# A change to a kernel

A Trainium2 kernel in raw Bass. Each change is traced through the code before it is run; then its result is given, and at the end why.

## The inputs

From the reference program:

~~~python
kernel_name = 'mk_hybrid_d1_jaxref_r4_f2c84c'
~~~

The reference program's inputs, by name, type and shape:

~~~text
L0_attn_a_X: float32 [4, 2048, 256]
L0_attn_a_q_proj: float32 [256, 256]
L0_attn_a_k_proj: float32 [256, 256]
L0_attn_a_v_proj: float32 [256, 256]
L0_attn_a_o_proj: float32 [256, 256]
L0_attn_b_W_k: float32 [256, 256]
L0_attn_b_W_v: float32 [256, 256]
L0_attn_b_W_c: float32 [256, 256]
L0_attn_b_leaky_key_beta: float32 [1, 16, 1, 1]
L0_attn_b_key_scale: float32 [1, 16, 1, 1]
L0_attn_b_v_coef: float32 [1, 16, 1, 1]
L0_attn_b_val_scale: float32 [1, 16, 1, 1]
L0_ffn_W_r: float32 [256, 256]
L0_ffn_W_k: float32 [256, 256]
L0_ffn_W_v: float32 [256, 256]
L0_ffn_mu_r: float32 [256]
L0_ffn_mu_k: float32 [256]
~~~

## The kernel

This version passes the check below. Parts that the changes do not touch are left out, as marked.

~~~python
from contextlib import ExitStack
import concourse.bass as bass
from concourse import mybir
F32 = mybir.dt.float32
BF16 = mybir.dt.bfloat16
I32 = mybir.dt.int32
ACT = mybir.ActivationFunctionType
ALU = mybir.AluOpType
AX_X = mybir.AxisListType.X
P = 128
B, S, D, H = 4, 2048, 256, 16
DK = D // H
KT = D // P
NT = S // P
CH = 512
NCH = S // CH
TB = CH // P
HG = 4
NHG = H // HG
VW = DK + 1
BL = CH // 32
EPS = 1e-5
NORM_EPS = 1e-10
SCALE = {"A": DK ** -0.5, "B": 1.0}
# ... lines 25 to 33 left out
for _runs, _part in ((K_RUNS, K_PART), (Q_RUNS, Q_PART)):
    assert all(_part[_r:_r + _n] == tuple(range(_p, _p + _n)) for _r, _p, _n in _runs)
# ... lines 36 to 39 left out
ATT = (("A", 0), ("A", 1), ("B", 0), ("B", 1), ("A", 2), ("A", 3), ("B", 2), ("B", 3))
NI = len(ATT) * NHG
def head_group():
    groups, sets = [], []
    for qc in range(NCH):
        d = TB * qc
        for kb in range(d + 1):
            g = len(groups)
            for half in range(2):
                groups.append([[(qc, kb, 2 * half + n, 0, CH, 0)] for n in range(2)])
            sets.append((g + 1, qc, kb, [(g + j // 2, j % 2, j, 0, CH, 0) for j in range(HG)], 2))
        g = len(groups)
        for half in range(2):
            groups.append([[(qc, d + 1, 2 * half + n, P, 3 * P, 0), (qc, d + 3, 2 * half + n, 3 * P, P, 3 * P)]
                           for n in range(2)])
        sets.append((g + 1, qc, d + 1, [(g + j // 2, j % 2, j, P, 3 * P, 0) for j in range(HG)], 0))
        sets.append((g + 1, qc, d + 3, [(g + j // 2, j % 2, j, 3 * P, P, 3 * P) for j in range(HG)], 2))
        g = len(groups)
        groups.append([[(qc, d + 2, 2 * n, 2 * P, 2 * P, 0), (qc, d + 2, 2 * n + 1, 2 * P, 2 * P, 2 * P)]
                       for n in range(2)])
        sets.append((g, qc, d + 2, [(g, j // 2, j, 2 * P, 2 * P, 2 * P * (j % 2)) for j in range(HG)], 1))
    return groups, sets
GROUPS, SETS = head_group()
NG = len(GROUPS)
NTOT = NI * NG
NS_BUF = 3
NP_BUF = 6
AHEAD = NS_BUF
HINT_AHEAD = 12
FRONT = -AHEAD - 1
FIRST_OF = [min(i for i, g in enumerate(GROUPS) if g[0][0][0] == qc) for qc in range(NCH)]
LAST_OF = [max(i for i, g in enumerate(GROUPS) if g[0][0][0] == qc) for qc in range(NCH)]
DIAG_OF = [min(i for i, g in enumerate(GROUPS) if g[0][0][0] == qc and g[0][0][1] == TB * qc) for qc in range(NCH)]
DIAG = [i for i, g in enumerate(GROUPS) if g[0][0][1] >= TB * g[0][0][0]]
KEY_LAST = [max(i for i, g in enumerate(GROUPS) if any(u[1] // TB == c for bk in g for u in bk)) for c in range(NCH)]
MAX_GB = 2
MAX_BUF = NS_BUF
MAX_PIECES = []
for _qb in range(NT):
    _n = _qb // TB + 1
    MAX_PIECES.append((_qb, 0, min(_n, MAX_GB)))
    if _n > MAX_GB:
        MAX_PIECES.append((_qb, MAX_GB, _n - MAX_GB))
NMP = len(MAX_PIECES)
MAX_HALF = sum(1 for _qb, _, _ in MAX_PIECES if _qb < NT // 2)
MAX_TURN = next(_i for _i in range(MAX_HALF + 1, NMP) if _i % MAX_BUF == 0 and MAX_PIECES[_i][2] < MAX_GB)
class Job:
    def __init__(self, kind, b, c, att, t0, off=None):
        self.kind, self.b, self.c, self.att, self.t0 = kind, b, c, att, t0
        self.off = off or OFFSETS[kind]
# ... lines 90 to 96 stand in the diff
T_M = {"load": -10, "o0": 0, "o1": 2, "ln": 3, "t0": 12, "t1": 14, "diff": 13, "shift": 16, "k0": 18, "k1": 20, "r0": 26,
       "r1": 28, "f0": 30, "f1": 32, "out": 34}
T_B = {"lnb": 32, "bt0": 40, "bt1": 46, "bk0": 48, "bk1": 50, "bv0": 52, "bv1": 54, "w": 55, "u": 57, "vt0": 59, "vt1": 61,
# ... lines 100 to 105 stand in the diff
OFFSETS = {"P": T_P, "MA": {**T_M, **T_B}, "MB": T_M}
def job_list():
    def start(k, c):
        return (k * NHG + c) * NG
    jobs = [Job("P", 0, c, 0, -90 + 14 * c, T_P0) for c in range(NCH)]
    for c in range(NCH):
        jobs.append(Job("P", 1, c, 1, start(0, c) + 2, {**T_P1, "load": -59} if c == 0 else T_P1))
    for k, b in ((1, 0), (2, 1), (5, 2), (6, 3)):
        jobs += [Job("MA", b, c, k + 1, start(k, c) + FRONT) for c in range(NCH)]
    for k, b in ((3, 0), (4, 1)):
        for c in range(NCH):
            jobs.append(Job("MB", b, c, k, start(k, c) + FRONT))
# ... lines 118 to 124 stand in the diff
FIRST_SLOT = -110
W_FIRST = (WQ, WK, WV)
W_LATER = (FR, FK, FV, BK, BV, WO, BC)
LAST_SLOT = NTOT + 140
def seg_at(slot):
    if slot < 1:
        return -1
    slot = min(slot, NTOT - 1)
    n, i = divmod(slot, NG)
    done = [qc for qc in range(NCH) if i > FIRST_OF[qc]]
    return n * NCH + len(done) - 1
class Part:
    def __init__(self, n, bank, before, seg):
        self.n, self.bank, self.before, self.seg = n, bank, before, seg
SIDE_BANKS = (4, 5, 6, 7)
def number_parts():
    order = sorted((j.t0 + j.off[name], i, seq, name)
                   for i, j in enumerate(JOBS) for seq, name in enumerate(PE_PARTS[j.kind])
                   if name != "flag" or j.c == NCH - 1)
    filled = {bk: 0 for bk in SIDE_BANKS}
    slots = []
    for n, (slot, i, _, name) in enumerate(order):
        seg = seg_at(slot)
        if slot < 0:
            bank = SIDE_BANKS[n % len(SIDE_BANKS)]
        elif slot >= NTOT:
            bank = 6 + n % 2
        else:
            bank = 7 - seg % 2
        JOBS[i].at[name] = Part(n, bank, filled[bank], seg + 1 if slot >= NTOT else seg)
        filled[bank] += 1
        slots.append((slot, bank))
    return slots
PART_SLOTS = number_parts()
def parts_before(bank, slot):
    return sum(1 for s, bk in PART_SLOTS if bk == bank and s < slot)
def number(kinds, what, of=lambda j: 1):
    n = 0
    for j in JOBS:
        if j.kind in kinds:
            j.at[what] = n
            n += of(j)
    return n
number(("P", "MA", "MB"), "job")
number(("MA", "MB"), "ffn")
number(("MA",), "ma")
number(("P",), "p")
number(("P", "MA"), "chan")
number(("P", "MA"), "unit", lambda j: 4 if j.kind == "P" else 2)
UNIT_STORES = [3 + 3 * (j.kind == "MA" and j.c == 0) for j in JOBS if j.kind != "MB"
               for _ in range(4 if j.kind == "P" else 2)]
NPARTS = 4
LN_ORDER = sorted((j.t0 + off, i, name) for i, j in enumerate(JOBS)
                  for name, off in j.off.items() if name in ("ln", "lnb"))
# ... lines 179 to 184 stand in the diff
    parts = [[next(j, None), j] for j in jobs]
    for slot in range(FIRST_SLOT, LAST_SLOT):
        main(slot)
        for p in parts:
            while p[0] is not None and p[0] <= slot:
                p[0] = next(p[1], None)
    assert all(p[0] is None for p in parts)
def hybrid_kernel(nc, t, out):
    with ExitStack() as ctx:
        def sb(name, shape, dt=F32):
            return ctx.enter_context(nc.sbuf_tensor(name, shape, dt))
        def sem(name):
            return ctx.enter_context(nc.semaphore(name))
        part_a = nc.dram_tensor("part_a", (2, 2, 3 * DK, H, S), BF16, kind="Internal").ap()
        part_b = nc.dram_tensor("part_b", (2, 3 * DK, H, S + 1), BF16, kind="Internal").ap()
        rows_d = nc.dram_tensor("max_rows", (3, HG * CH), BF16, kind="Internal").ap()
        o_d = nc.dram_tensor("o_chan", (2, KT, P, S), F32, kind="Internal").ap()
        x2_d = nc.dram_tensor("x_mid", (B, S, D), F32, kind="Internal").ap()
        wT = sb("wT", [P, 10, KT, D])
        k_st = sb("k_st", [P, HG, S], BF16)
        q_st = sb("q_st", [P, HG, S], BF16)
        v_st = sb("v_st", [P, 2, NT, H, VW])
        probs = sb("probs", [P, NP_BUF, 2 * CH])
        o_norm = sb("o_norm", [P, NCH, BL, 32])
        o_blk = sb("o_blk", [P, 2, CH])
        o_out = sb("o_out", [P, 2, CH])
        o_in = sb("o_in", [P, KT, CH])
        x_buf = sb("x_buf", [P, 2, TB, D])
# ... lines 213 to 244 left out
        n_max = sb("n_max", [P, NCH])
# ... lines 246 to 249 left out
        flags = {"A": sb("flags_a", [1, 2, H + 2 * NHG], I32), "B": sb("flags_b", [1, 1, H + 2 * NHG], I32)}
# ... lines 251 to 276 left out
        s_x = [sem(f"x_loaded{i}") for i in range(2)]
        s_x_out = [sem(f"x_stored{i}") for i in range(2)]
        s_ln = sem("norm_ready")
        s_part = sem("part_in_psum")
# ... lines 281 to 289 left out
        s_o_in = sem("o_chunk_loaded")
# ... lines 291 to 305 left out
        s_k = [sem(f"keys_loaded{c}") for c in range(NCH)]
        s_q = [sem(f"queries_loaded{c}") for c in range(NCH)]
# ... lines 308 to 312 left out
        s_ot = sem("o_channel_major")
# ... lines 314 to 318 left out
        def turned_bank(n, half):
            return 2 * ((n * NG + AHEAD - 1) % NS_BUF) + 1 if half else 1
        def flags_of(k):
            a, b = ATT[k]
            return flags[a][:, b % 2 if a == "A" else 0, :]
        def first_of_instance(slot):
            n, i = divmod(slot + AHEAD, NG)
            return n if i == 0 and 0 <= n < NI else None
        @block.sync
        def _(sp):
# ... lines 329 to 331 left out
            def load_weight(i):
                w = t["weights"][i]
                if i in (WO, BC):
                    for kt in range(KT):
                        for two in range(2):
                            src = w.rearrange("(m p) (k g j e) -> p m k g j e", p=P, k=KT, g=2, j=HG)[:, :, kt, two]
                            dst = w_nat[:, i].rearrange("p m (k j g e) -> p m k j g e", k=KT, j=HG, g=2)[:, :, kt, :, two]
                            for m in range(KT):
                                sp.dma_start(dst[:, m], src[:, m]).then_inc(s_w[i], 16)
                else:
                    sp.dma_start(w_nat[:, i], w.rearrange("(m p) d -> p m d", p=P)).then_inc(s_w[i], 16)
            def load_x(j):
                n = j.at["job"]
                if n >= 2:
                    left = JOBS[n - 2]
                    if left.kind == "P":
                        sp.wait_ge(s_ln, left.at["ln"] + 1)
                    else:
                        sp.wait_ge(s_x_out[n % 2], 16 * x_stores(n - 2))
                if j.kind == "MB":
                    sp.wait_ge(s_x_out[JOB["MA", j.b, j.c].at["job"] % 2], 16 * x_stores(JOB["MA", j.b, j.c].at["job"]))
                src = x2_v if j.kind == "MB" else x_d
                sp.dma_start(x_buf[:, n % 2], src[j.b, j.c]).then_inc(s_x[n % 2], 16)
            def x_stores(n):
                return sum(1 for j in JOBS[n % 2:n + 1:2] if j.kind != "P")
            def p_job(j):
                if j.b or j.c >= 2:
                    yield j.t0 + j.off["load"]
                    load_x(j)
                for i in range(4):
                    yield j.t0 + j.off[f"u{i}"] + j.off["store"]
                    u = j.at["unit"] + i
                    sp.wait_ge(s_low, u + 1)
                    for r in range(3):
                        sp.dma_start(part_a[j.b % 2, i % 2, r * DK:(r + 1) * DK, (i // 2) * 8:(i // 2 + 1) * 8,
                                            j.c * CH:(j.c + 1) * CH].rearrange("e h n -> h e n"),
                                     parts[:, u % NPARTS, r, :]).then_inc(s_store[u % NPARTS], 16)
# ... lines 369 to 374 stand in the diff
                sp.wait_ge(s_x2, 2 * (j.at["ffn"] + 1))
                dst = x2_v if j.kind == "MA" else out_d
                sp.dma_start(dst[j.b, j.c], x_buf[:, n % 2]).then_inc(s_x_out[n % 2], 16)
                if j.kind == "MB":
                    return
                for m in range(KT):
                    yield j.t0 + j.off["store"] + 2 * m
                    u = j.at["unit"] + m
                    sp.wait_ge(s_low, u + 1)
                    for r in range(3):
                        rows = part_b[j.b % 2, r * DK:(r + 1) * DK, m * 8:(m + 1) * 8, :].rearrange("e h n -> h e n")
                        sp.dma_start(rows[:, :, 1 + j.c * CH:1 + (j.c + 1) * CH],
                                     parts[:, u % NPARTS, r, :]).then_inc(s_store[u % NPARTS], 16)
                        if j.c == 0:
                            sp.dma_start(rows[:, :, 0:1], parts[:, u % NPARTS, r, 0:1],
                                         allow_slow_non_contiguous=True).then_inc(s_store[u % NPARTS], 16)
            def load_o(j):
                f = j.at["ffn"]
                if f >= 1:
# ... lines 394 to 399 stand in the diff
                n, qc = divmod(sg, NCH)
                k, hg = divmod(n, NHG)
                i = (k * KT + hg // 2) * NCH + qc
                sp.wait_ge(s_ot, i + 1)
                if k >= 2:
                    last = [j for j in FFN if ATT.index(("A" if j.kind == "MA" else "B", j.b)) == k - 2][-1]
                    sp.wait_ge(s_o_in, 32 * (last.at["ffn"] + 1))
                sp.dma_start(o_d[k % 2, hg // 2, :, qc * CH:(qc + 1) * CH], o_out[:, i % 2, :]).then_inc(s_o_out[i % 2], 16)
            def chunk_stored(k, c):
                a, b = ATT[k]
                j = JOB["P" if a == "A" else "MA", b, c]
                for u in range(j.at["unit"], j.at["unit"] + (4 if a == "A" else 2)):
                    sp.wait_ge(s_store[u % NPARTS], stored(u))
            def load_keys(n, c):
                k, hg = divmod(n, NHG)
                a, b = ATT[k]
                if n >= 1:
                    sp.wait_ge(s_scores, (n - 1) * NG + KEY_LAST[c] + 1)
                if hg == 0:
                    chunk_stored(k, c)
                src = part_a[b % 2, 1] if a == "A" else part_b[b % 2]
                for r, part, rows in K_RUNS:
                    sp.dma_start(k_st[r * DK:(r + rows) * DK, :, c * CH:(c + 1) * CH],
                                 src[part * DK:(part + rows) * DK, hg * HG:(hg + 1) * HG,
                                     c * CH:(c + 1) * CH]).then_inc(s_k[c], 16)
            def load_queries(n, c):
                k, hg = divmod(n, NHG)
                a, b = ATT[k]
                if n >= 1:
                    sp.wait_ge(s_scores, (n - 1) * NG + LAST_OF[c] + 1)
# ... lines 430 to 432 left out
                at = c * CH + (a == "B")
# ... lines 434 to 439 left out
            def place_maxima(n):
                k, hg = divmod(n, NHG)
                if hg == 0 and ATT[k][0] == "A":
                    sp.wait_ge(s_fl, ATT[k][1] + 1)
                if n == ATT.index(("B", 0)) * NHG:
                    sp.wait_ge(s_setup, 1)
                grp = sp.value_load(flags_of(k)[:, H + hg:H + hg + 1])
                with sp.If(grp > 0):
                    for c in range(NCH):
                        sp.wait_ge(s_q[c], 16 * (len(Q_RUNS) + 1) * (n + 1))
                    for j in range(HG):
                        flag = sp.value_load(flags_of(k)[:, hg * HG + j:hg * HG + j + 1])
                        with sp.If(flag > 0):
                            for half in range(2):
                                sp.wait_ge(s_mx["row"], 2 * (n * HG + j) + half + 1)
                                rows = q_st[MROW:KROWS, j, half * (S // 2):(half + 1) * (S // 2)]
                                for r in range(3):
                                    sp.dma_start(rows[r:r + 1].rearrange("o (t q) -> o t q", t=NT // 2),
                                                 m_part[half][r][:, :]).then_inc(s_mx[f"placed{half}"], 16)
                        with sp.Else():
                            sp.sem_inc(s_mx["placed0"], 48)
                            sp.sem_inc(s_mx["placed1"], 48)
                with sp.Else():
                    sp.sem_inc(s_mx["placed0"], 48 * HG)
                    sp.sem_inc(s_mx["placed1"], 48 * HG)
            FFN = [j for j in JOBS if j.kind != "P"]
            loads = {}
            for n in range(NI):
                k, hg = divmod(n, NHG)
                for c in range(NCH):
                    free = [(n - 1) * NG + g[c] - AHEAD + 1 if n else FIRST_SLOT for g in (LAST_OF, KEY_LAST)]
                    j = JOB["P" if ATT[k][0] == "A" else "MA", ATT[k][1], c]
                    there = FIRST_SLOT if hg else j.t0 + (j.off["u3"] + j.off["store"] if j.kind == "P" else j.off["store"] + 2) + 2
                    loads.setdefault(max(free[0], there), []).append((load_queries, n, c))
                    loads.setdefault(max(free[1], there), []).append((load_keys, n, c))
            def main(slot):
                for load, n, c in loads.get(slot, ()):
                    load(n, c)
                n = first_of_instance(slot)
# ... lines 479 to 488 stand in the diff
                         allow_slow_non_contiguous=True).then_inc(s_par, 16)
            sp.dma_start(mu[:, 1, :], t["mu_k"].rearrange("(k p) -> p k", p=P),
                         allow_slow_non_contiguous=True).then_inc(s_par, 16)
            col = "a h b c -> h (a b c)"
            row = "a h b c -> (a b c) h"
            sp.dma_start(head_col[:, 0:1], t["beta"].rearrange(col)).then_inc(s_par, 16)
            sp.dma_start(head_col[:, 1:2], t["v_coef"].rearrange(col)).then_inc(s_par, 16)
            sp.dma_start(head_col[:, 2:3], t["key_scale"].rearrange(col)).then_inc(s_par, 16)
            sp.dma_start(head_row[:, :], t["val_scale"].rearrange(row)).then_inc(s_par, 16)
            load_weight(WO)
            load_weight(BC)
            sp.wait_ge(s_rows_set, 1)
            sp.dma_start(rows_d, q_st[0:3, 0, :]).then_inc(s_rows, 16)
            sp.wait_ge(s_rows, 16)
            interleaved([p_job(j) if j.kind == "P" else m_job(j) for j in JOBS], main)
            for i in range(2):
                sp.wait_ge(s_x_out[i], 16 * sum(1 for j in JOBS[i::2] if j.kind != "P"))
        @block.gpsimd
        def _(pool):
            steps = [0]
            def step(ins):
                steps[0] += 1
                ins.then_inc(s_pool, 1)
            def settle():
                pool.wait_ge(s_pool, steps[0])
            step(pool.memset(ident[:, :], 0.0))
            settle()
            step(pool.affine_select(out=ident[:, :], in_=ident[:, :], compare_op=ALU.not_equal, fill=1.0, base=0,
# ... lines 517 to 558 left out
            def p_job(j):
                if j.c == 0:
                    yield j.t0 + j.off["u0"]
                    if j.att >= 2:
                        pool.wait_ge(s_pv, (j.att - 1) * NHG * NG)
                    pool.memset(v_st[0:1, j.att % 2, 0, :, DK:VW], 1.0).then_inc(s_one, 1)
                for i in range(4):
                    yield j.t0 + j.off[f"u{i}"] + 2
                    low_part(j.at["unit"] + i)
            def m_job(j):
                f = j.at["ffn"]
                yield j.t0 + j.off["diff"]
                earlier = [i for i in JOBS if i.t0 < j.t0]
                if f >= 1:
                    pool.wait_ge(s_part, [i for i in earlier if i.kind != "P"][-1].at["r1"].n + 1)
                if any(i.kind == "P" for i in earlier):
                    pool.wait_ge(s_part, [i for i in earlier if i.kind == "P"][-1].at["n"].n + 1)
# ... lines 576 to 579 left out
                for m in range(KT):
                    yield j.t0 + j.off["k1"] + 1 + 2 * m
                    pool.wait_ge(*emptied(j.at[f"k{m}"]))
                    pool.tensor_tensor(buf_u[:, m, :], buf_u[:, m, :], buf_u[:, m, :], ALU.mult).then_inc(s_kact, 1)
                if j.kind == "MB":
                    return
                n = j.at["ma"]
                for m in range(KT):
                    yield j.t0 + j.off["bk1"] + 1 + 2 * m
                    pool.wait_ge(s_kblk, 2 * n + m + 1)
                    pool.wait_ge(s_part, j.at["r1"].n + 1)
                    pool.tensor_tensor(buf_a[:, m, :], k_blk[:, m, :], k_blk[:, m, :], ALU.mult).then_inc(s_ksq, 1)
                for m in range(KT):
                    yield j.t0 + j.off["w"] + m
# ... lines 594 to 596 left out
                for i in range(2):
                    yield j.t0 + j.off[f"vt{i}"] + 1
# ... lines 599 to 601 left out
                yield j.t0 + j.off["vb"]
                pool.wait_ge(s_vfac, n + 1)
                dst = v_st[:, j.att % 2, TB * j.c:TB * (j.c + 1), :, 0:DK]
                src = buf_v[:, :, :].rearrange("p t (h e) -> p t h e", e=DK)
                fac = v_fac[:, :].rearrange("p (t h) -> p t h", t=TB).unsqueeze(3).to_broadcast([P, TB, H, DK])
                last = pool.tensor_tensor(dst, src, fac, ALU.mult)
# ... lines 608 to 612 left out
                for m in range(KT):
                    yield j.t0 + j.off["low"] + 2 * m
                    low_part(j.at["unit"] + m)
            def mask(g):
                n, i = divmod(g, NG)
# ... lines 618 to 622 left out
                elif kb == 1:
# ... lines 624 to 630 left out
            def main(slot):
                g = slot + 2
                if 0 <= g < NTOT and g % NG in DIAG:
                    mask(g)
            interleaved([p_job(j) if j.kind == "P" else m_job(j) for j in JOBS], main)
        @block.scalar
        def _(act):
# ... lines 638 to 644 left out
            def setup():
                yield JOBS[1].t0
# ... lines 647 to 655 left out
            def p_job(j):
                if j.b == 0:
                    for kt in range(KT):
                        yield j.t0 + j.off[f"t{kt}"]
                        part = j.at[f"t{kt}"]
                        act.wait_ge(s_part, part.n + 1)
                        nc.scalar.copy(xT[:, j.at["chan"] % 2, kt, :], ps[:, part.bank, :]).then_inc(s_side[part.bank], 1)
                for i in range(4):
                    yield j.t0 + j.off[f"u{i}"]
                    u, part = j.at["unit"] + i, j.at[f"u{i}"]
                    act.wait_ge(s_part, part.n + 1)
# ... lines 667 to 669 left out
                for i in range(2):
                    yield j.t0 + j.off[f"v{i}"]
                    part = j.at[f"v{i}"]
                    act.wait_ge(s_part, part.n + 1)
                    dst = v_st[:, j.att % 2, TB * j.c + 2 * i:TB * j.c + 2 * i + 2, :, 0:DK]
                    src = ps[:, part.bank, :].rearrange("p (t h e) -> p t h e", t=2, e=DK)
                    nc.scalar.copy(dst, src).then_inc(s_side[part.bank], 1)
            def m_job(j):
                for m in range(KT):
                    yield j.t0 + j.off[f"k{m}"]
                    part = j.at[f"k{m}"]
                    act.wait_ge(s_part, part.n + 1)
                    nc.scalar.activation(buf_u[:, m, :], ps[:, part.bank, :], ACT.Relu).then_inc(s_side[part.bank], 1)
                for i in range(2):
                    yield j.t0 + j.off[f"r{i}"]
                    part = j.at[f"r{i}"]
                    act.wait_ge(s_part, part.n + 1)
                    earlier = [o for o in JOBS if o.t0 < j.t0 and o.kind == "MA"]
# ... lines 688 to 693 left out
                if j.kind == "MB":
                    return
                for m in range(KT):
                    yield j.t0 + j.off[f"bv{m}"]
                    part = j.at[f"bv{m}"]
                    act.wait_ge(s_part, part.n + 1)
# ... lines 700 to 702 left out
                for i in range(2):
                    yield j.t0 + j.off[f"vt{i}"]
                    part = j.at[f"vt{i}"]
                    act.wait_ge(s_part, part.n + 1)
                    nc.scalar.copy(buf_v[:, 2 * i:2 * i + 2, :].rearrange("p t d -> p (t d)"),
                                   ps[:, part.bank, :]).then_inc(s_side[part.bank], 1)
            def main(slot):
# ... lines 710 to 716 left out
                nc.scalar.activation(probs[:, g % NP_BUF, :], ps[:, bk:bk + 2, :].rearrange("p a n -> p (a n)"), ACT.Exp,
                                     scale=SCALE[ATT[g // (NHG * NG)][0]]).then_inc(s_probs, 1)
            interleaved([setup()] + [p_job(j) if j.kind == "P" else m_job(j) for j in JOBS], main)
        @block.tensor
        def _(pe):
# ... lines 722 to 745 left out
            def setup(slot):
                if slot == JOBS[1].t0:
                    for n, i in enumerate(W_LATER):
                        weight(len(W_FIRST) + n, i)
                if slot == JOBS[3].t0:
# ... lines 751 to 760 left out
            def turn(part, src, kt):
# ... lines 762 to 764 left out
                last.then_inc(s_part, 1)
            def project_channels(part, w, m, src):
# ... lines 767 to 770 left out
                last.then_inc(s_part, 1)
            def project_tokens(part, w, half, src):
# ... lines 773 to 778 left out
                last.then_inc(s_part, 1)
            def p_job(j, at):
                src = xT[:, j.at["chan"] % 2]
                for kt in range(KT):
                    if at == j.off[f"t{kt}"]:
                        pe.wait_ge(s_ln, j.at["ln"] + 1)
                        turn(j.at[f"t{kt}"], xn, kt)
                for i in range(4):
                    if at == j.off[f"u{i}"]:
                        for kt in range(KT):
                            pe.wait_ge(*emptied(j.at[f"t{kt}"]))
                        if j is JOBS[0]:
                            pe.wait_ge(s_wt, len(W_FIRST))
                        project_channels(j.at[f"u{i}"], WQ + i % 2, i // 2, src)
                for i in range(2):
                    if at == j.off[f"v{i}"]:
                        project_tokens(j.at[f"v{i}"], WV, i, src)
                if at == j.off["n"]:
                    part = j.at["n"]
                    if j is JOBS[0]:
                        pe.wait_ge(s_const, 2)
                    pe.wait_ge(s_sq, 4 * (j.at["p"] + 1))
                    free_bank(part)
                    for i in range(4):
                        last = pe.matmul(ps[32 * i:32 * (i + 1), part.bank, :], head_sel[:, :],
                                         squares[:, 2 * (i % 2) + i // 2, :], start=True, stop=True)
                    last.then_inc(s_part, 1)
                if at == j.off["flag"] and j.c == NCH - 1:
                    part = j.at["flag"]
                    pe.wait_ge(s_flc, j.b + 1)
                    free_bank(part)
                    pe.matmul(ps[0:1, part.bank, 0:P], n_top[:, :], ident[:, :], start=True,
                              stop=True).then_inc(s_part, 1)
            def m_job(j, at):
                f = j.at["ffn"]
                for i in range(2):
# ... lines 815 to 821 stand in the diff
                        pe.wait_ge(s_ln, j.at["ln"] + 1)
                        turn(j.at[f"t{kt}"], xn, kt)
                for m in range(KT):
                    if at == j.off[f"k{m}"]:
                        pe.wait_ge(s_xk, f + 1)
                        project_channels(j.at[f"k{m}"], FK, m, buf_k)
                for i in range(2):
                    if at == j.off[f"r{i}"]:
                        pe.wait_ge(s_xr, f + 1)
                        project_tokens(j.at[f"r{i}"], FR, i, buf_a)
                for i in range(2):
                    if at == j.off[f"f{i}"]:
                        pe.wait_ge(s_kact, 2 * (f + 1))
                        project_tokens(j.at[f"f{i}"], FV, i, buf_u)
                if j.kind == "MB":
                    return
                src = xT[:, j.at["chan"] % 2]
                for kt in range(KT):
                    if at == j.off[f"bt{kt}"]:
                        pe.wait_ge(s_ln, j.at["lnb"] + 1)
                        turn(j.at[f"bt{kt}"], xn, kt)
                for w, name in ((BK, "bk"), (BV, "bv")):
                    for m in range(KT):
                        if at == j.off[f"{name}{m}"]:
                            for kt in range(KT):
                                pe.wait_ge(*emptied(j.at[f"bt{kt}"]))
                            project_channels(j.at[f"{name}{m}"], w, m, src)
                for i in range(2):
                    if at == j.off[f"vt{i}"]:
# ... lines 851 to 858 left out
                        last.then_inc(s_part, 1)
# ... lines 860 to 888 left out
            def flagged(n):
# ... lines 890 to 892 left out
                for j in range(HG):
                    with body(f"check{j}"):
                        if j == 0 and n:
                            pe.wait_ge(s_probs, n * NG)
# ... lines 897 to 904 left out
                with body("masked"):
                    end = (n + 1) * NG - AHEAD
                    pe.wait_ge(s_mx["placed0"], 48 * HG * (n + 1))
                    slots(n * NG - AHEAD, end - HINT_AHEAD, True)
# ... lines 909 to 911 left out
            def scores(g, masked):
                n, i = divmod(g, NG)
                qc = GROUPS[i][0][0][0]
                if masked and i == AHEAD - 1:
                    pe.wait_ge(s_mx["row"], 2 * HG * (n + 1))
                if masked and i == FIRST_OF[NCH // 2]:
# ... lines 918 to 920 left out
                if i == FIRST_OF[qc]:
                    pe.wait_ge(s_q[qc], 16 * (len(Q_RUNS) + 1) * (n + 1))
                if i == DIAG_OF[qc]:
                    pe.wait_ge(s_k[qc], 16 * len(K_RUNS) * (n + 1))
                for bank, units in enumerate(GROUPS[i]):
                    o = ps[:, 2 * (g % NS_BUF) + bank, :]
                    for qc, kb, j, q0, w, col in units:
                        mask = masked and kb >= TB * qc
                        last = matmul(o[:, col:col + w], k_st[0:KROWS, j, kb * P:(kb + 1) * P],
                                      q_st[0:KROWS, j, qc * CH + q0:qc * CH + q0 + w], start=True, stop=not mask,
# ... lines 931 to 935 left out
            def values_there(n, qc):
                k, hg = divmod(n, NHG)
                a, b = ATT[k]
                if hg:
                    return
                if a == "A":
                    for i in range(2):
                        pe.wait_ge(*emptied(JOB["P", b, qc].at[f"v{i}"]))
                    if qc == 0:
                        pe.wait_ge(s_one, b + 1)
                else:
                    pe.wait_ge(s_vb, JOB["MA", b, qc].at["ma"] + 1)
            def products(slot):
                n, i = divmod(slot, NG)
                k, hg = divmod(n, NHG)
                for at, qc, kb, units, freed in SETS:
                    if at != i:
                        continue
                    sg = n * NCH + qc
# ... lines 955 to 958 left out
                    if kb == TB * qc:
                        values_there(n, qc)
                    bank = 6 + sg % 2
                    if kb == 0:
                        if parts_before(bank, slot):
                            pe.wait_ge(s_side[bank], parts_before(bank, slot))
                        if sg >= 2:
                            pe.wait_ge(s_o, sg - 1)
                    for grp, half, j, q0, w, col in units:
                        p = probs[:, (n * NG + grp) % NP_BUF, half * CH + col:half * CH + col + w]
                        last = pe.matmul(ps[32 * j:32 * j + VW, bank, q0:q0 + w],
                                         v_st[:, k % 2, kb, hg * HG + j, :], p,
                                         start=(kb == 0), stop=(kb >= TB * qc), skip_group_check=True)
                    if freed:
                        last.then_inc(s_pv, freed)
            def slots(first, end, masked):
                for slot in range(first, end):
# ... lines 976 to 980 left out
                    for j in JOBS:
# ... lines 982 to 987 left out
            def flag_hint(n):
                k, hg = divmod(n, NHG)
                if n == NI or (hg == 0 and ATT[k][0] == "A"):
# ... lines 991 to 994 left out
            for n in range(NI):
                k, hg = divmod(n, NHG)
                if hg == 0 and ATT[k][0] == "A":
                    pe.wait_ge(s_fl, ATT[k][1] + 1)
# ... lines 999 to 1004 left out
                if to_flagged is not None:
                    branch.branch_hint(to_flagged)
                nc.switch_bb(f"heads{n}_plain", parent=from_start)
                end = (n + 1) * NG - AHEAD
                slots(n * NG - AHEAD, end - HINT_AHEAD, False)
# ... lines 1010 to 1014 left out
            for n in range(NI):
# ... lines 1016 to 1018 left out
        def _(dve):
# ... lines 1020 to 1067 left out
            def copy_out(part, dst):
                dve.wait_ge(s_part, part.n + 1)
                nc.vector.tensor_copy(dst, ps[:, part.bank, :]).then_inc(s_side[part.bank], 1)
            def x_there(j):
                n = j.at["job"]
                dve.wait_ge(s_x[n % 2], 16 * (n // 2 + 1))
# ... lines 1074 to 1081 left out
                    step(nc.vector.tensor_tensor(left, src, high, ALU.subtract))
                    settle()
                nc.vector.tensor_copy(mid, left).then_inc(s_rest, 1)
            def params():
                yield FIRST_SLOT
                dve.wait_ge(s_par, 6 * 16)
                nc.vector.tensor_scalar(head_col[:, 2:3], head_col[:, 2:3], KEY_SCALE_MAX / EXP_SCALING, None,
                                        ALU.min).then_inc(s_hp_dve, 1)
                yield JOBS[3].t0
                dve.wait_ge(s_hp_ps, 1)
                for kt in range(KT):
                    step(nc.vector.tensor_copy(decay[:, kt:kt + 1], ps[:, 0, 2 * kt:2 * kt + 1]))
                    step(nc.vector.tensor_copy(v_coef[:, kt:kt + 1], ps[:, 0, 2 * kt + 1:2 * kt + 2]))
                    step(nc.vector.tensor_scalar(v_rest[:, kt:kt + 1], ps[:, 0, 2 * kt + 1:2 * kt + 2], -1.0, 1.0, ALU.mult,
                                                 ALU.add))
                step(nc.vector.tensor_copy(k_scale[:, :], ps[:, 0, 4:8]))
                step(nc.vector.tensor_copy(v_scale[:, :], ps[:, 1, 0:H]))
                row = nw_u[0:1, 0:H]
                step(nc.vector.tensor_copy(row, ps[0:1, 2, 0:H]))
                settle()
                step(nc.vector.tensor_tensor(nw_u[0:1, H:2 * H], row, row, ALU.mult))
                settle()
                step(nc.vector.tensor_scalar(flags["B"][:, 0, 0:H], nw_u[0:1, H:2 * H], SAFE, None, ALU.is_gt))
                step(nc.vector.tensor_reduce(fl_any[:, :], nw_u[0:1, H:2 * H].rearrange("o (g j) -> o g j", j=HG), AX_X,
                                             ALU.max))
                settle()
                step(nc.vector.tensor_scalar(flags["B"][:, 0, H:H + NHG], fl_any[:, :], SAFE, None, ALU.is_gt))
                step(nc.vector.tensor_scalar(flags["B"][:, 0, H + NHG:H + 2 * NHG], fl_any[:, :], SAFE, None, ALU.is_le))
# ... lines 1110 to 1116 stand in the diff
                if j.b > 0:
                    for kt in range(KT):
                        yield j.t0 + j.off[f"t{kt}"]
                        copy_out(j.at[f"t{kt}"], xT[:, j.at["chan"] % 2, kt, :])
                for i in range(4):
                    yield j.t0 + j.off[f"u{i}"]
                    u, part = j.at["unit"] + i, j.at[f"u{i}"]
                    dve.wait_ge(s_high, 4 * j.at["p"] + i + 1)
                    split(u, ps[:, part.bank, :], part)
                    if i == 0:
                        ffn = [o for o in JOBS if o.t0 < j.t0 and o.kind != "P"]
                        if ffn:
                            dve.wait_ge(s_part, ffn[-1].at["r1"].n + 1)
                        if j.at["p"]:
                            dve.wait_ge(s_part, [o for o in JOBS if o.t0 < j.t0 and o.kind == "P"][-1].at["n"].n + 1)
                    high = parts[:, u % NPARTS, 0, :]
                    nc.vector.tensor_tensor(squares[:, i, :], high, high, ALU.mult).then_inc(s_sq, 1)
                yield j.t0 + j.off["n"]
                part = j.at["n"]
                dve.wait_ge(s_part, part.n + 1)
                nc.vector.tensor_reduce(n_max[:, j.c:j.c + 1], ps[:, part.bank, :], AX_X,
                                        ALU.max).then_inc(s_side[part.bank], 1)
                if j.c < NCH - 1:
                    return
                dve.wait_ge(*emptied(part))
                nc.vector.tensor_reduce(n_top[:, :], n_max[:, :], AX_X, ALU.max).then_inc(s_flc, 1)
                yield j.t0 + j.off["flag"]
                part = j.at["flag"]
                dve.wait_ge(s_part, part.n + 1)
# ... lines 1146 to 1162 left out
            def m_job(j):
# ... lines 1164 to 1167 left out
                for i in range(2):
                    yield j.t0 + j.off[f"o{i}"]
                    x_there(j)
                    part = j.at[f"o{i}"]
                    dve.wait_ge(s_part, part.n + 1)
# ... lines 1173 to 1175 left out
                yield j.t0 + j.off["ln"]
                normalize(j)
                for kt in range(KT):
                    yield j.t0 + j.off[f"t{kt}"]
                    copy_out(j.at[f"t{kt}"], xf[:, kt, 1:CH + 1])
                earlier = [i for i in JOBS if i.t0 < j.t0]
                if f >= 1:
                    dve.wait_ge(s_part, [i for i in earlier if i.kind != "P"][-1].at["r1"].n + 1)
                if any(i.kind == "P" for i in earlier):
                    dve.wait_ge(s_part, [i for i in earlier if i.kind == "P"][-1].at["n"].n + 1)
                dve.wait_ge(*emptied(j.at["t1"]))
                step(nc.vector.tensor_tensor(buf_a[:, 1, :], xf[:, 1, 1:CH + 1], xf[:, 1, 0:CH], ALU.subtract))
                yield j.t0 + j.off["shift"]
# ... lines 1189 to 1196 left out
                if j.c < NCH - 1:
# ... lines 1198 to 1200 left out
                for i in range(2):
                    yield j.t0 + j.off[f"f{i}"]
                    part = j.at[f"f{i}"]
                    dve.wait_ge(s_part, part.n + 1)
# ... lines 1205 to 1213 left out
                if j.kind == "MB":
                    return
                normalize(j)
                for kt in range(KT):
                    yield j.t0 + j.off[f"bt{kt}"]
                    copy_out(j.at[f"bt{kt}"], xT[:, j.at["chan"] % 2, kt, :])
                for m in range(KT):
                    yield j.t0 + j.off[f"bk{m}"]
                    part = j.at[f"bk{m}"]
                    dve.wait_ge(s_part, part.n + 1)
# ... lines 1224 to 1227 left out
                    if m == KT - 1 and j.c < NCH - 1:
                        step(nc.vector.tensor_copy(k_last[:, :], kT[:, :, CH - 1]))
                    nc.vector.transpose(k_blk[:, m, :], kT[:, m, :]).then_inc(s_kblk, 1)
                yield j.t0 + j.off["u"]
# ... lines 1232 to 1236 left out
                if j.c < NCH - 1:
# ... lines 1238 to 1240 left out
                yield j.t0 + j.off["klen"]
# ... lines 1242 to 1254 left out
                yield j.t0 + j.off["vlen"]
# ... lines 1256 to 1261 left out
                yield j.t0 + j.off["split"]
# ... lines 1263 to 1306 left out
            def maxima(n):
                k, hg = divmod(n, NHG)
                if hg == 0 and ATT[k][0] == "A":
                    dve.wait_ge(s_fl, ATT[k][1] + 1)
# ... lines 1311 to 1315 left out
                            row_maxima(n, j)
                        with dve.Else():
                            dve.sem_inc(s_mx["scores"], NMP)
                            dve.sem_inc(s_mx["turned"], 2)
                            dve.sem_inc(s_mx["used"], NMP)
                            dve.sem_inc(s_mx["col"], 2)
                            dve.sem_inc(s_mx["step"], 6)
                            dve.sem_inc(s_mx["row"], 2)
                with dve.Else():
                    dve.sem_inc(s_mx["scores"], NMP * HG)
                    dve.sem_inc(s_mx["turned"], 2 * HG)
                    dve.sem_inc(s_mx["used"], NMP * HG)
                    dve.sem_inc(s_mx["col"], 2 * HG)
                    dve.sem_inc(s_mx["step"], 6 * HG)
                    dve.sem_inc(s_mx["row"], 2 * HG)
            def take(n, qc):
                k, hg = divmod(n, NHG)
                sg = n * NCH + qc
                dve.wait_ge(s_pv, n * NG + LAST_OF[qc] + 1)
                nc.vector.transpose(o_blk[:, sg % 2, :], ps[:, 6 + sg % 2, :]).then_inc(s_o, 1)
                dve.wait_ge(s_o, sg + 1)
                o = o_blk[:, sg % 2, :].rearrange("p (t e) -> p t e", e=32)
                step(nc.vector.tensor_scalar(den[:, :], o[:, :, DK], 1.0e-37, None, ALU.max))
                settle()
                step(nc.vector.reciprocal(rec[:, :], den[:, :]))
                settle()
                step(nc.vector.tensor_tensor(o_norm[:, qc, :, (hg % 2) * DK:(hg % 2 + 1) * DK], o[:, :, 0:DK],
                                             rec[:, :].unsqueeze(2).to_broadcast([P, BL, DK]), ALU.mult))
# ... lines 1344 to 1352 stand in the diff
                    maxima(n)
                n, i = divmod(slot, NG)
                if 0 <= n < NI and i in LAST_OF:
                    take(n, LAST_OF.index(i))
            interleaved([params()] + [p_job(j) if j.kind == "P" else m_job(j) for j in JOBS], main)
_WEIGHTS = ["L0_attn_a_q_proj", "L0_attn_a_k_proj", "L0_attn_a_v_proj", "L0_attn_a_o_proj", "L0_ffn_W_r", "L0_ffn_W_k",
            "L0_ffn_W_v", "L0_attn_b_W_k", "L0_attn_b_W_v", "L0_attn_b_W_c"]
_OTHERS = {"X": "L0_attn_a_X", "beta": "L0_attn_b_leaky_key_beta", "key_scale": "L0_attn_b_key_scale",
           "v_coef": "L0_attn_b_v_coef", "val_scale": "L0_attn_b_val_scale", "mu_r": "L0_ffn_mu_r",
           "mu_k": "L0_ffn_mu_k"}
def kernel(**inputs):
    import numpy as _np
    import concourse.bacc as _bacc
    from concourse import mybir as _mybir
    from concourse.bass_utils import run_bass_kernel_spmd as _run
    nc = _bacc.Bacc("TRN2", target_bir_lowering=False, num_devices=1)
    arrays, aps = {}, {}
    for name in _WEIGHTS + list(_OTHERS.values()):
        a = _np.ascontiguousarray(inputs[name])
        arrays[f"in_{name}"] = a
        aps[name] = nc.dram_tensor(f"in_{name}", a.shape, _mybir.dt.from_np(a.dtype), kind="ExternalInput").ap()
    out = nc.dram_tensor("out_0", (B, S, D), F32, kind="ExternalOutput").ap()
    tensors = {short: aps[name] for short, name in _OTHERS.items()}
    tensors["weights"] = [aps[name] for name in _WEIGHTS]
    hybrid_kernel(nc, tensors, out)
    r = _run(nc, [arrays], core_ids=[0])
    return r.results[0]["out_0"]
~~~

## The check

Each version is built for the chip and then run in the instruction-level simulator with its race detector on. The run must end, and the outputs must be finite and agree with the reference within bounds. A version can fail by a data race, a semaphore race, a deadlock, NaN or inf, wrong values, a read of memory that it has not written, or a refusal by the build. The simulator fills memory that was never written with NaN and refuses most reads of bytes that still belong to an earlier tile.

## Change 1, to the kernel above

~~~diff
--- before.py
+++ after.py
@@ -90,7 +90,7 @@
         self.at = {}
 T_P = {"load": -10, "ln": 0, "t0": 8, "t1": 12, "u0": 14, "u1": 16, "u2": 18, "u3": 20, "v0": 22, "v1": 24, "n": 28,
        "flag": 31, "store": 4}
-T_P0 = {"load": -10, "ln": 0, "t0": 6, "t1": 8, "u0": 14, "u1": 16, "u2": 18, "u3": 20, "v0": 22, "v1": 24, "n": 28,
+T_P0 = {"load": -16, "ln": -5, "t0": 6, "t1": 8, "u0": 14, "u1": 16, "u2": 18, "u3": 20, "v0": 22, "v1": 24, "n": 28,
         "flag": 31, "store": 4}
 T_P1 = {"load": -10, "ln": 0, "t0": 8, "t1": 10, "u0": 13, "u1": 18, "u2": 20, "u3": 22, "v0": 24, "v1": 26, "n": 30,
         "flag": 33, "store": 4}
@@ -100,6 +100,7 @@
        "klen": 58, "vlen": 64, "split": 91, "vb": 75, "low": 94, "store": 98}
 T_END = {"load": -10, "o0": 0, "o1": 2, "ln": 2, "t0": 9, "t1": 11, "diff": 10, "shift": 13, "k0": 16, "k1": 18, "r0": 20,
          "r1": 22, "f0": 25, "f1": 27, "out": 30}
+T_LAST = {**T_END, "o_load": -4}
 PE_PARTS = {"P": ("t0", "t1", "u0", "u1", "u2", "u3", "v0", "v1", "n", "flag"),
             "MB": ("o0", "o1", "t0", "t1", "k0", "k1", "r0", "r1", "f0", "f1")}
 PE_PARTS["MA"] = PE_PARTS["MB"] + ("bt0", "bt1", "bk0", "bk1", "bv0", "bv1", "vt0", "vt1")
@@ -118,7 +119,7 @@
             jobs.append(Job("P", b + 2, c, k + 1, start(k, c) + 29))
     jobs += [Job("MB", 2, c, 7, start(7, c) + FRONT) for c in range(NCH - 1)]
     jobs.append(Job("MB", 2, NCH - 1, 7, start(7, NCH - 2) + 32, T_END))
-    jobs += [Job("MB", 3, c, 7, start(7, 3) + (16, 37, 58, 82)[c], T_END) for c in range(NCH)]
+    jobs += [Job("MB", 3, c, 7, start(7, 3) + (10, 24, 43, 69)[c], T_LAST) for c in range(NCH)]
     jobs.sort(key=lambda j: j.t0)
     return jobs
 JOBS = job_list()
@@ -179,6 +180,8 @@
 for _n, (_, _i, _name) in enumerate(LN_ORDER):
     JOBS[_i].at[_name] = _n
 JOB = {(j.kind, j.b, j.c): j for j in JOBS}
+LAST_JOB = JOB["MB", B - 1, NCH - 1]
+assert LAST_JOB is JOBS[-1]
 def stored(u):
     return 16 * sum(UNIT_STORES[u % NPARTS:u + 1:NPARTS])
 def interleaved(jobs, main):
@@ -369,6 +372,8 @@
             def m_job(j):
                 yield j.t0 + j.off["load"]
                 load_x(j)
+                if "o_load" in j.off:
+                    yield j.t0 + j.off["o_load"]
                 load_o(j)
                 yield j.t0 + j.off["out"]
                 n = j.at["job"]
@@ -394,6 +399,8 @@
                     sp.wait_ge(s_part, FFN[f - 1].at["o1"].n + 1)
                 k = ATT.index(("A" if j.kind == "MA" else "B", j.b))
                 for m in range(KT):
+                    if j is LAST_JOB and m == KT - 1:
+                        continue
                     sp.wait_ge(s_o_out[j.c % 2], 16 * ((k * KT + m) * (NCH // 2) + j.c // 2 + 1))
                     sp.dma_start(o_in[:, m, :], o_d[k % 2, m, :, j.c * CH:(j.c + 1) * CH]).then_inc(s_o_in, 16)
             def store_o(sg):
@@ -479,10 +486,11 @@
                 if n is not None:
                     place_maxima(n)
                 n, i = divmod(slot - 2, NG)
-                if 0 <= n < NI and i in LAST_OF and n % 2:
+                if 0 <= n < NI and i in LAST_OF and n % 2 and (n, i) != (NI - 1, NG - 1):
                     store_o(n * NCH + LAST_OF.index(i))
-            for c in range(2):
-                load_x(JOB["P", 0, c])
+            load_x(JOB["P", 0, 0])
+            sp.wait_ge(s_x[0], 16)
+            load_x(JOB["P", 0, 1])
             for i in (FR, FK, FV, BK, BV):
                 load_weight(i)
             sp.dma_start(mu[:, 0, :], t["mu_r"].rearrange("(k p) -> p k", p=P),
@@ -815,7 +823,11 @@
                     if at == j.off[f"o{i}"]:
                         if f == 0:
                             pe.wait_ge(s_wt, 10)
-                        pe.wait_ge(s_o_in, 32 * (f + 1))
+                        if j is LAST_JOB:
+                            pe.wait_ge(s_o_in, 32 * f + 16)
+                            pe.wait_ge(s_ot, len(ATT) * KT * NCH)
+                        else:
+                            pe.wait_ge(s_o_in, 32 * (f + 1))
                         project_tokens(j.at[f"o{i}"], WO if j.kind == "MA" else BC, i, o_in)
                 for kt in range(KT):
                     if at == j.off[f"t{kt}"]:
@@ -1110,7 +1122,9 @@
                 settle()
                 dve.sem_inc(s_setup, 1)
             def p_job(j):
-                yield j.t0
+                yield j.t0 + j.off["ln"]
+                if j.b == 0 and j.c:
+                    dve.wait_ge(s_part, JOB["P", 0, j.c - 1].at["t1"].n + 1)
                 x_there(j)
                 statistics(j, 0, TB)
                 normalize(j)
@@ -1344,9 +1358,13 @@
                 if hg % 2:
                     i = (k * KT + hg // 2) * NCH + qc
                     settle()
-                    if i >= 2:
+                    dst = o_out[:, i % 2, :]
+                    if sg == NI * NCH - 1:
+                        dve.wait_ge(s_part, JOBS[-2].at["o1"].n + 1)
+                        dst = o_in[:, KT - 1, :]
+                    elif i >= 2:
                         dve.wait_ge(s_o_out[i % 2], 16 * (i // 2))
-                    nc.vector.transpose(o_out[:, i % 2, :], o_norm[:, qc, :, :].rearrange("p t e -> p (t e)")).then_inc(s_ot, 1)
+                    nc.vector.transpose(dst, o_norm[:, qc, :, :].rearrange("p t e -> p (t e)")).then_inc(s_ot, 1)
             def main(slot):
                 n = first_of_instance(slot)
                 if n is not None:
~~~

### Trace

1. The hunks, in order.
 - `T_P0`: "load" goes from -10 to -16 and "ln" from 0 to -5, for P jobs of b=0. Touches `x_buf`, `xn`, `s_x`, `s_ln`.
 - New `T_LAST`: `T_END` plus "o_load" at -4.
 - Jobs MB 3,c: start offsets go from (16,37,58,82) to (10,24,43,69), with `T_LAST`.
 - `LAST_JOB` and an assert that it is `JOBS[-1]`.
 - SP `m_job`: a yield between `load_x` and `load_o`.
 - SP `load_o`: the last job skips m=1. Touches `o_in`, `s_o_in`, `s_o_out`.
 - SP `main`: the last `store_o` is dropped. The first two x loads are serialised.
 - PE: `LAST_JOB` waits `s_o_in` at 32f+16 and `s_ot` at 64.
 - DVE `p_job`: starts at "ln", with an `s_part` wait on the previous chunk's t1.
 - DVE `take`: the last transpose goes to `o_in[:, KT - 1, :]` after a wait on `JOBS[-2]` o1.

2. Slot arithmetic. For each qc, `head_group` appends 2(4qc+1)+2+1 = 8qc+5 groups: 5, 13, 21, 29. So NG=68, FIRST_OF=(0,5,18,39), LAST_OF=(4,17,38,67), NTOT=2176. `start(7,3)` = 31*68 = 2108; call it s.

3. Prologue on SP. P 0,c has t0 = -90+14c. Chunk 2 loads at -62-16 = -78 and chunk 3 at -64, both after FIRST_SLOT=-110. Each waits `s_ln` of the job two earlier, whose ln sits at -95 or -81 on DVE. Does DVE depend on a later SP slot for those? `x_there` for jobs 0 and 1 needs only the loads before `interleaved`. These are separated by `sp.wait_ge(s_x[0], 16)`, which the first load meets alone. This closes.

4. Prologue on DVE. ln(c) is at -95+14c and waits PE's t1(c-1) at -96+14c. Can PE's t1(1) at -68 be stuck behind DVE? The part order is t0(0), t1(0), u0, u1, u2, u3(0), t0(1), v0(0), t1(1): number 8, whose bank was last held by part 4, u2(0). DVE empties that at its slot -72, ahead of ln(2) at -67. The pattern repeats for c=3. The new wait also protects `xn` until t1(c-1) has been read by the PE. This closes.

5. The last transpose. `o_in[:, 1, :]` is [128,512] fp32, the same shape as an `o_out` half, and lies in SBUF, legal for VectorE. Its previous readers are the o0/o1 matmuls of `JOBS[-2]`, covered by `dve.wait_ge(s_part, JOBS[-2].at["o1"].n + 1)`. PE's `s_ot` target is 8*2*4 = 64, and the last i is (7*2+1)*4+3 = 63, so 64 is reached. `s_o_in` gets 32f from earlier jobs and 16 from m=0, matching 32f+16. The dropped store has no remaining reader, because m=1 is skipped. The counts agree.

6. SP order for the final four jobs. Call them J0..J3, with t0 = s+10, s+24, s+43, s+69. No other job starts between them: MB 2,3 is at s-68+32 = s-36, and the rest are earlier. So they hold consecutive job numbers N..N+3.
 - J0: load s+0, load_o s+6, out s+40.
 - J1: load s+14, load_o s+20, out s+54.
 - J2: load s+33, load_o s+39, out s+73.
 - J3: load s+59, load_o s+65, out s+99.

7. `x_buf` reuse. `load_x` for job n does `sp.wait_ge(s_x_out[n % 2], 16 * x_stores(n - 2))`, and `x_stores(n-2)` counts non-P jobs in `JOBS[n % 2:n - 1:2]`, so job n-2 itself is included.
 - J0: n-2 is MB 2,2, at t0 = s-68-4; its out is the default +34, i.e. s-38, before s+0. Closes.
 - J1: n-2 is MB 2,3, out s-36+30 = s-6, before s+14. Closes.
 - J2: n-2 is J0, whose store is issued at s+40, but the wait sits at s+33.
 - J3: n-2 is J1, out s+54, before s+59. Closes.

8. Following J2. Can J0's store come ahead of slot s+33 on SP? `interleaved` advances a generator only while `p[0] <= slot`, and J0 yields `j.t0 + j.off["out"]` = s+40 before its `sp.dma_start(dst[j.b, j.c], x_buf[:, n % 2]).then_inc(s_x_out[n % 2], 16)`. So SP's stream holds the wait first and the store behind it. Can anything else raise `s_x_out[N % 2]`? The printed increment is only that line, and each non-P job gives exactly 16. At the wait the count is 16 short. SP is one in-order instruction stream, so it blocks for good. The old offsets gave load s+48 against out s+46, which was in order.

9. A second look at `load_o`. `store_o` for chunk qc of the last instance is issued in `main` at LAST_OF+2: s+6, s+19, s+40. `main` runs before the generators in a slot. J0's load_o at s+6 and J1's at s+20 follow their stores. J2's load_o at s+39 waits `s_o_out[0]` for chunk 2, m=1, at 16*((7*2+1)*2+1+1), including the store issued at s+40. The queue would block there too, even if step 8 were absent.

10. Knock-on effects. With SP stopped at s+33, J2's x and o loads, J0's output store and all later ones never issue. PE later waits on `s_o_in` and DVE on `s_x`, so they stop as well.

11. The other overlaps of J0 and J1, now 14 apart: J1's t0 copy into `xf` at J0+23 is after J0's shift at 13. J1's k0 at J0+30 is after J0's f1 at 27 on the PE, and MATMULs finish in program order by the Trainium skill's TensorE page, so `buf_u` is read before ACT rewrites it. No race appears in the printed lines.

12. Weighing. The prologue and the `o_in` shortcut close on printed waits. The SP self-wait in step 8 is certain on every schedule and is reached first, at slot s+33; step 9's would come next. The forecast is a hang: SP waits for a store that stands behind it in its own queue.

Verdict before the run: it deadlocks (chance of passing: 3 in 100).

### Result

The version deadlocked.

~~~text
DeadlockException: Deadlock detected!
simulate(): machine quiescent with 5 timeline(s) still parked — deadlock:
  Core 0: SP waits for an instruction of its own.
  The program has branches, so an instruction said to be still to come may never run.
  Core 0: SP is stuck at I-4872 (EventSemaphore, just before kernel.py:357): x_stored0 (Sem124) is 288 and must be >= 304. SP I-4883 (DMACopy, kernel.py:382) would add 16, but comes 7 instructions after this wait, on the same engine; 1 more instruction would add to it.
  Core 0: PE is stuck at I-109286 (EventSemaphore, just before kernel.py:762): o_chunk_loaded (Sem143) is 960 and must be >= 992. SP I-4876 (DMACopy, kernel.py:405) would add 16, but comes 3 instructions after I-4872, where SP is stuck; 2 more instructions would add to it.
  Core 0: PL is stuck at I-7205 (EventSemaphore, just before kernel.py:587): part_in_psum (Sem127) is 572 and must be >= 576. PE I-51939 (Matmult, kernel.py:762) adds 1 on each pass of its loop, and PE is stuck in that loop at I-109286; 558 more instructions would add to it.
  Core 0: ACT is stuck at I-14499 (EventSemaphore, just before kernel.py:725): scores (Sem167) is 2155 and must be >= 2156. PE I-52557 (Matmult, kernel.py:762) adds 1 on each pass of its loop, and PE is stuck in that loop at I-109286; 2175 more instructions would add to it.
  Core 0: DVE is stuck at I-127567 (EventSemaphore, just before kernel.py:1187): x_loaded0 (Sem122) is 368 and must be >= 384. SP I-4873 (DMACopy, kernel.py:357) would add 16, but comes 1 instruction after I-4872, where SP is stuck.
~~~

## Trying a fix

Step 8 found it: `x_stored0` stays at 288, and the missing 16 to reach 304 is J0's output store, 7 instructions behind the wait on SP. Step 9 names the next block, J2's `load_o` ahead of a store at s+40. Both loads must move past s+40.

~~~diff
--- before.py
+++ after.py
@@ -101,5 +101,5 @@
 T_END = {"load": -10, "o0": 0, "o1": 2, "ln": 2, "t0": 9, "t1": 11, "diff": 10, "shift": 13, "k0": 16, "k1": 18, "r0": 20,
          "r1": 22, "f0": 25, "f1": 27, "out": 30}
-T_LAST = {**T_END, "o_load": -4}
+T_LAST = {**T_END, "load": -2, "o_load": -2}
 PE_PARTS = {"P": ("t0", "t1", "u0", "u1", "u2", "u3", "v0", "v1", "n", "flag"),
             "MB": ("o0", "o1", "t0", "t1", "k0", "k1", "r0", "r1", "f0", "f1")}
~~~

J2's loads move to s+41, behind J0's output and chunk 2's `store_o` at s+40. The other loads fall at s+8, s+22 and s+67, after the stores they need and before their own o0. J3's loads also precede J2's output at s+73. Job starts, part numbers and counts stay. The risk is a buffer race in left-out lines, from jobs 14 apart, that the hang hid; the printed waits show none. Chance of passing: 88 in 100.

The patched version passed the check.

The pass confirms that moving both loads behind s+40 ends the hang; it does not test `load` and `o_load` apart, and the patched version was not run on a chip. The patch cures the fault and keeps the packed starts. "Both loads must move past s+40" is too strict: s+40 itself would do, since `main` and J0 go before J2 in a slot. It gives up the earlier x load in all four jobs, though only J2 needed it, and with both offsets equal the new yield separates nothing.

## Why change 1 failed

`interleaved` fixes SP's instruction order at build time by slot, and an engine stream cannot pass its own unmet wait. The message shows that rule. The Trainium skill's DMA page agrees that semaphore waits happen on the issuing sequencer before dispatch, so a chip would hang too; not run. Before the change, only the spacing of the job starts kept J2's load behind J0's store; the same wait stood there.

The trace in hindsight. The forecast of a hang was right, and steps 6 to 8 decided it. The result bears out step 8's shortfall of 16 and step 10's stalls: PE at 960 of 992 on `o_chunk_loaded`, DVE at 368 of 384 on `x_loaded0`. Step 9's second block recounts correctly (target 512, the 32nd store on that semaphore) but the run did not reach it; the patched version does not have it. Steps 4 and 11 rest partly on left-out lines such as `free_bank`; the patched version's pass supports the prologue, the closer job spacing and the `o_in` shortcut in simulation.

To carry over. When job start slots are packed closer in a statically interleaved queue, compute for each wait the slot of the last increment it counts. If that increment is issued by the same engine, it must stand earlier in that engine's order, for both the buffer-reuse wait and the staged-data wait.
